# A change to a kernel

A Trainium2 kernel in raw Bass. Each change is traced through the code before it is run; then its result is given, and at the end why.

## The inputs

The reference program's inputs, by name, type and shape:

~~~text
x: float32 [6250, 256]
src: int32 [200000]
dst: int32 [200000]
L0_gnn_W: float32 [512, 256]
L0_gnn_b: float32 [256]
L0_mix_Wqkv: float32 [256, 768]
L0_mix_Wout: float32 [256, 256]
L0_mix_gamma: float32 [256]
L0_ffn_router_w: float32 [8, 256]
L0_ffn_w1: float32 [8, 256, 256]
L0_ffn_b1: float32 [8, 256]
L0_ffn_w2: float32 [8, 256, 256]
L0_ffn_b2: float32 [8, 256]
~~~

## The kernel

This version passes the check below. Parts that the changes do not touch are left out, as marked.

~~~python
from contextlib import ExitStack
import concourse.bass as bass
from concourse import mybir
F32 = mybir.dt.float32
F16 = mybir.dt.float16
I32 = mybir.dt.int32
U32 = mybir.dt.uint32
ALU = mybir.AluOpType
ACT = mybir.ActivationFunctionType
AX = mybir.AxisListType
P = 128
NODES = 6250
# ... lines 13 to 17 left out
EXPERTS = 8
# ... lines 19 to 23 left out
BLOCKS = -(-NODES // P)
LAST_ROWS = NODES - (BLOCKS - 1) * P
NODES_PAD = BLOCKS * P
EDGES_PER_NODE = EDGES // NODES
ZONE_TILES = 16
ZONE_NODES = ZONE_TILES * P // EDGES_PER_NODE
ZONE_BACK = (P - ZONE_NODES) // 2
TILES = BLOCKS * P * EDGES_PER_NODE // P
ZONES = TILES // ZONE_TILES
# ... lines 33 to 46 left out
MAIN_TILE = HEAD0_TILE + 2 * ZONE_TILES
TURN_TILES = 14 * ZONE_TILES
TURN_PERIODS = 8
TURNS = 5
LAST_PERIODS = BLOCKS - TURNS * TURN_PERIODS
LAST_TILES = TILES - MAIN_TILE - TURNS * TURN_TILES
LAG = 2
HI_ON_VECTOR = GROUPS - 2
IDX_CHUNK = TURN_TILES // 2
assert BLOCKS == GROUP * GROUPS == B1_BLOCKS * B1_TURNS + 1 == B2_BLOCKS * B2_TURNS + 1
assert B1_BLOCKS % 2 == 0 and B2_BLOCKS % KV_BUFS == 0
assert TILES % TURN_TILES == 0 and MAIN_TILE % RING == 0
# ... lines 59 to 68 left out
def b2_tiles(k):
    extra = 8
    count = [0] + [extra + (B2_TILES - extra) * n // B2_BLOCKS for n in range(1, B2_BLOCKS + 1)]
    return range(count[k], count[k + 1])
def steps(periods, tiles, rate):
    count = [min(tiles, int(rate * k)) for k in range(periods * EXPERTS)] + [tiles]
    return [(*divmod(k + LAG, EXPERTS), range(count[k], count[k + 1])) for k in range(periods * EXPERTS)]
TURN_STEPS = steps(TURN_PERIODS, TURN_TILES, TURN_TILES / (TURN_PERIODS * EXPERTS))
LAST_STEPS = steps(LAST_PERIODS, LAST_TILES, 3.75)[:-LAG]
def zones_ended(tiles):
    return [j // ZONE_TILES for j in tiles if j % ZONE_TILES == ZONE_TILES - 1]
def b1_order():
    order = []
    for k in range(B1_BLOCKS):
        order.append(("xn", k))
        order += [("zone", z) for z in zones_ended(b1_tiles(k))]
    return order
def b2_order():
    return [("zone", z) for k in range(B2_BLOCKS) for z in zones_ended(b2_tiles(k))]
def main_order(plan, heads):
    order = []
# ... lines 90 to 99 stand in the diff
        if e == EXPERTS - 1 and m in heads:
            order.append(("tokens", m + 1))
    return order
def stand_alone(engine, passed):
    engine.sem_inc(passed, 1)
class Uses:
    def __init__(self, base, order):
# ... lines 107 to 123 stand in the diff
    def __init__(self, number, half, parity):
        self.n, self.half, self.par = number, half, parity
# ... lines 126 to 131 stand in the diff
            return ctx.enter_context(nc.sbuf_tensor("sb_" + name, [rows, cols], dt))
        def bank(name):
            return ctx.enter_context(nc.psum_tensor("ps_" + name, [P, 512], F32))
        def sem(name):
            return ctx.enter_context(nc.semaphore(name))
        table = nc.dram_tensor("xn_table", [NODES_PAD, 2 * D], F16, kind="Internal").ap()
        xnt_dram = nc.dram_tensor("xn_transposed", [BLOCKS * P, D], F32, kind="Internal").ap()
        kv_dram = nc.dram_tensor("keys_values", [NODES_PAD, 2 * D], F32, kind="Internal").ap()
        zone_sum = [bank("zone0"), bank("zone1")]
        turned = bank("turned")
        proj = bank("proj")
        hidden = [bank("hidden0"), bank("hidden1")]
        expert = [bank("expert0"), bank("expert1")]
        kv_bank = [proj, hidden[0]]
        cst = sb("consts", C_COLS)
        eye = cst[:, C_EYE:C_EYE + P]
        head_mask = cst[:, C_MASK:C_MASK + P]
        iota_e = cst[:, C_IOTA:C_IOTA + EXPERTS]
        iota16 = sb("iota16", P, F16)
        shifted16 = sb("shifted16", 3 * P, F16)
        deg4 = sb("deg4", 4, F16)
# ... lines 153 to 160 left out
        router = sb("router", KC * EXPERTS)
        b1_col = sb("b1_col", EXPERTS * KC)
        b2_row = sb("b2_row", D, rows=EXPERTS)
        ring = sb("ring", RING * (2 * D + 1), F16)
        onehot = sb("onehot", OH_RING * P, F16)
        idx = sb("idx", TILES, I32)
        idx_now = sb("idx_now", TURN_TILES, I32)
        rel = sb("rel", TILES)
        rel_now = sb("rel_now", TURN_TILES)
        far = sb("far", TILES)
# ... lines 171 to 193 left out
        WE = EXPERTS * KC * D
        w1_sb = arena[:, 0:WE].rearrange("p (e k h) -> p e k h", e=EXPERTS, k=KC)
        w2_sb = arena[:, WE:2 * WE].rearrange("p (e k h) -> p e k h", e=EXPERTS, k=KC)
        def buf(tensor, n, first=0):
            return tensor[:, first + n * D:first + (n + 1) * D]
# ... lines 199 to 208 left out
        tokens = buf(arena, 14, late)
# ... lines 210 to 212 left out
        combine_t = stage[0:EXPERTS, 4 * D:4 * D + P]
# ... lines 214 to 249 left out
        logits = small[:, 136:144]
# ... lines 251 to 282 left out
        turn_filled, turn_read = sem("turn_filled"), sem("turn_read")
# ... lines 284 to 314 left out
        def _(sp):
# ... lines 316 to 324 left out
            loads = [
# ... lines 326 to 334 left out
                (b2_row[:, :], b2),
            ]
            assert len(loads) == WEIGHT_LOADS == 2 * (GROUPS - 2)
# ... lines 338 to 347 left out
            def store_block(b, k, use):
                sp.wait_ge(turn_read, use + 1)
# ... lines 350 to 352 left out
            def store_turn(i):
                uses = Uses(i * USES_B1 + BASE_B1, b1_order())
                for k in range(B1_BLOCKS):
                    store_block(i * B1_BLOCKS + k, k, uses["xn", k])
            turns_w1, turns_w2 = (-(-n * EXPERTS * KC // B1_BLOCKS) for n in (1, 2))
# ... lines 358 to 379 left out
            load_block(Block_(0, 0, 0))
            load_block(Block_(1, 0, 1))
# ... lines 382 to 388 left out
            def period(b, rows, load):
                if load:
# ... lines 391 to 393 left out
                    load_block(Block_(b.n + 2, b.half + 1, b.par))
                sp.wait_ge(expert_added, (b.n + 1) * EXPERTS + 2)
                sp.dma_start(out[bass.ds(b.n * P, rows), :],
                             out_sb[b.par][0:rows]).then_inc(out_stored[b.par], 16)
            with sp.Fori(0, TURNS) as s:
                for m in range(TURN_PERIODS):
                    period(block_at(s * TURN_PERIODS, s * (TURN_PERIODS // 2), m), P, True)
            first = TURNS * TURN_PERIODS
            for m in range(LAST_PERIODS):
                b = block_at(first, first // 2, m)
# ... lines 404 to 407 left out
        def _(pool):
            pool.iota(rel[:, :].bitcast(I32), [[ZONE_NODES, ZONES], [0, ZONE_TILES]], base=-ZONE_BACK,
# ... lines 410 to 435 left out
            with pool.Fori(0, TILES // TURN_TILES) as s:
                for j in range(TURN_TILES):
                    if j % IDX_CHUNK == 0:
                        pool.tensor_copy(idx_now[:, j:j + IDX_CHUNK],
                                         idx[:, bass.ds(s * TURN_TILES + j, IDX_CHUNK)]).then_inc(idx_copied, 1)
                        pool.wait_ge(idx_copied, s * (TURN_TILES // IDX_CHUNK) + j // IDX_CHUNK + 1)
                    if j % GATHERS_PER_WAIT == 0:
                        pool.wait_ge(tiles_used, s * TURN_TILES + j + GATHERS_PER_WAIT)
# ... lines 444 to 446 left out
        def _(pe):
# ... lines 448 to 450 left out
            def sum_tile(tile0, ring0, zone0, j):
# ... lines 452 to 454 left out
                first, last = j % ZONE_TILES == 0, j % ZONE_TILES == ZONE_TILES - 1
                if first:
                    pe.wait_ge(zone_copied, zone0 + j // ZONE_TILES + 1)
                pe.wait_ge(landed[j % RING], (ring0 + j // RING + 1) * 16)
                pe.wait_ge(onehot_made, tile0 + j + 1)
                pe.matmul(bank_[:, 0:D], oh, rows[:, 0:D], start=first, stop=False, skip_group_check=True)
                pe.matmul(bank_[:, 0:D + 1], oh, rows[:, D:2 * D + 1], start=False, stop=last,
                          skip_group_check=True).then_inc(tiles_used, 1)
            def turn(use, ins, width):
                pe.wait_ge(turn_read, use)
# ... lines 465 to 467 left out
            def turn_zone(uses, zone0, z):
                pe.wait_ge(zone_copied, zone0 + z + 3)
                turn(uses["zone", z], zone_sb[z % 2], D).then_inc(turn_filled, 1)
# ... lines 471 to 495 left out
            def transpose_xn(b, use):
                pe.wait_ge(xn_copied, b + 1)
                turn(use, xn_b, D).then_inc(turn_filled, 1)
            def keys_values(b, k, use):
                pe.wait_ge(turn_read, use + 1)
# ... lines 501 to 505 left out
            with pe.Fori(0, B1_TURNS) as i:
                uses = Uses(i * USES_B1 + BASE_B1, b1_order())
# ... lines 508 to 520 left out
            pe.wait_ge(turn_read, USE_KMAX_ROW + 1)
# ... lines 522 to 530 left out
            with pe.Fori(0, B2_TURNS) as i:
                uses = Uses(i * USES_B2 + BASE_B2, b2_order())
                tile0, zone0 = i * B2_TILES + B1_TURNS * B1_TILES, i * 2 + 2 * B1_TURNS
                for k in range(B2_BLOCKS):
                    for j in b2_tiles(k):
                        sum_tile(tile0, i + B1_TURNS, zone0, j)
                    add_context(i * B2_BLOCKS + k, k % KV_BUFS)
                    for z in zones_ended(b2_tiles(k)):
                        turn_zone(uses, zone0, z)
            def project(b):
                pe.wait_ge(xnt_landed[b.par], b.half * 16 + 16)
                if not b.first:
                    pe.wait_ge(proj_read, 2 * b.n)
                for c in range(KC):
                    mm = pe.matmul(proj[:, :], halves(xnt[b.par])[:, c, :], w_aq3[:, c, :],
                                   start=c == 0, stop=c == KC - 1)
                mm.then_inc(proj_filled, 1)
            def turn_q(b, use):
                pe.wait_ge(q_ready, b.n + 1)
                pe.wait_ge(sums_staged, b.n + 1)
                turn(use, q_soft, D)
                for n in range(4):
                    move = (n - 1) * ZONE_NODES - ZONE_BACK
# ... lines 554 to 561 stand in the diff
                              start=c == 0, stop=c == KC - 1, skip_group_check=True)
                for c in range(KC):
                    mm = pe.matmul(proj[:, D:2 * D], halves(q_turned[:, 0:D])[:, c, :], w_mix3[:, c, :],
                                   start=c == 0, stop=c == KC - 1, skip_group_check=True)
                mm.then_inc(proj_filled, 1)
            def turn_tokens(b, use):
                pe.wait_ge(tokens_ready, b.n + 1)
                turn(use, tokens, D).then_inc(turn_filled, 1)
            def route(b, use):
                pe.wait_ge(turn_read, use)
                for c in range(KC):
                    mm = pe.matmul(turned[:, 0:EXPERTS], halves(tokens_t[b.par])[:, c, :], router3[:, c, :],
                                   start=c == 0, stop=c == KC - 1, skip_group_check=True)
                mm.then_inc(turn_filled, 1)
            def turn_combine(b, use):
                pe.wait_ge(turn_read, use)
                pe.wait_ge(combine_made, b.n + 1)
                pe.transpose(turned[0:EXPERTS, 0:P], combine[b.par], eye).then_inc(turn_filled, 1)
            def add_b2(b, use):
                pe.wait_ge(turn_read, use)
                pe.matmul(turned[:, 0:D], combine_t, b2_row[:, :], start=True, stop=True,
                          skip_group_check=True).then_inc(turn_filled, 1)
            def up(b, e):
                pe.wait_ge(hidden_act, b.n * EXPERTS + e + 1)
                for j in range(KC):
                    for c in range(KC):
                        mm = pe.matmul(hidden[e % 2][:, j * P:(j + 1) * P],
                                       w1_sb[:, e, c, j * P:(j + 1) * P], halves(tokens_t[b.par])[:, c, :],
                                       start=c == 0, stop=c == KC - 1, skip_group_check=True)
                mm.then_inc(hidden_filled, 1)
            def down(n, e):
                pe.wait_ge(hidden_act, n + 3)
                pe.wait_ge(expert_added, n + 1)
                for c in range(KC):
# ... lines 596 to 626 stand in the diff
                    sum_tile(HEAD0_TILE, HEAD0_TILE // RING, HEAD0_TILE // ZONE_TILES, j)
            project(b0)
            add_context(BLOCKS - 1, 0, LAST_ROWS, True)
            sum_part(0)
            turn_q(b0, uses0["q", 0])
            pe.wait_ge(k_chain, 6)
            turn(uses0["context", 0], ctx_sb, D).then_inc(turn_filled, 1)
            sum_part(1)
            pe.wait_ge(turn_read, uses0["context", 0] + 1)
            pe.wait_ge(proj_read, 1)
            for c in range(KC):
                mm = pe.matmul(proj[:, c * D:(c + 1) * D], halves(ctx_t)[:, c, :], w_out3[:, c, :],
                               start=True, stop=True, skip_group_check=True)
            mm.then_inc(mix_filled, 1)
            turn_zone(uses0, HEAD0_TILE // ZONE_TILES, 0)
            pe.wait_ge(mix_ready, 1)
            mix(b0, uses0["q", 0])
# ... lines 644 to 663 stand in the diff
        @block.scalar
        def _(act):
            act.sem_inc(zone_copied, 2)
            act.sem_inc(hidden_act, 2)
            act.sem_inc(kv_copied, 2)
            for g in range(GROUPS):
                act.wait_ge(rstd_made, g + 1)
                for b in range(GROUP):
                    xb = xn_all[:, g * GROUP + b, :]
                    ins = act.activation(xb, xb, ACT.Identity, bias=shift7[g % 2][:, b:b + 1],
                                         scale=rstd7[g % 2][:, b:b + 1])
                ins.then_inc(xn_made, 1)
                if g >= HI_ON_VECTOR:
                    continue
                act.wait_ge(xn_made, g + 1)
                if g >= 2:
                    act.wait_ge(rows_stored[g % 2], 16 * (g // 2))
                act.activation(rows16_of(g)[:, :, 0:D], xn_all[:, g * GROUP:(g + 1) * GROUP, :],
                               ACT.Copy).then_inc(hi_made, 1)
            act.wait_ge(flag_made, 1)
            some_far = act.value_load(flag[0:1, 0:1], min_val=0, max_val=P * NODES_PAD)
# ... lines 685 to 690 left out
            def copy_zone(tile0, zone0, z):
                act.wait_ge(tiles_used, tile0 + (z + 1) * ZONE_TILES + RING)
                act.wait_ge(zone_added, zone0 + z + 1)
# ... lines 694 to 700 left out
            def copy_xnt(i, k, use):
                act.wait_ge(turn_filled, use + 1)
                act.wait_ge(xnt_stored[k % 2], kv_uses(i, k) * 16 + 16)
                act.activation(xnt_b[k % 2], turned[:, 0:D], ACT.Copy).then_inc(turn_read, 1)
# ... lines 705 to 711 left out
            with act.Fori(0, B1_TURNS) as i:
                uses = Uses(i * USES_B1 + BASE_B1, b1_order())
# ... lines 714 to 722 left out
                act.wait_ge(k_shifted, b + 1)
                act.activation(k_b[n][0:rows], k_b[n][0:rows], ACT.Exp).then_inc(k_exped, 1)
            with act.Fori(0, B2_TURNS) as i:
                for k in range(B2_BLOCKS):
                    exp_keys(i * B2_BLOCKS + k, k % KV_BUFS)
                    for z in zones_ended(b2_tiles(k)):
                        copy_zone(i * B2_TILES + B1_TURNS * B1_TILES, i * 2 + 2 * B1_TURNS, z)
            exp_keys(BLOCKS - 1, 0, LAST_ROWS)
            def exp_q(b):
                act.wait_ge(proj_read, 2 * b.n + 1)
                act.activation(q_soft, q_soft, ACT.Exp).then_inc(q_exped, 1)
            def copy_q(b, use):
                act.wait_ge(turn_filled, use + 1)
                act.activation(q_turned, turned[:, 0:D + 1], ACT.Copy).then_inc(turn_read, 1)
            def copy_tokens(b, use):
                act.wait_ge(turn_filled, use + 1)
                act.activation(tokens_t[b.par], turned[:, 0:D], ACT.Copy).then_inc(turn_read, 1)
            def gelu(b, e):
                act.wait_ge(hidden_filled, b.n * EXPERTS + e + 1)
                act.wait_ge(expert_filled, b.n * EXPERTS + e + 1)
                for j in range(KC):
# ... lines 744 to 750 stand in the diff
                    act.wait_ge(turn_filled, uses["combine", m] + 1)
                    act.activation(combine_t, turned[0:EXPERTS, 0:P], ACT.Copy).then_inc(turn_read, 1)
                gelu(b, e)
                if e == 0:
# ... lines 755 to 785 stand in the diff
            dve.sem_inc(zone_added, 2)
            dve.sem_inc(expert_added, 2)
            dve.sem_inc(pre_added, 1)
            class Chain:
                def __init__(self, done, before, links=0):
                    self.done, self.before, self.links = done, before, links
                def link(self, ins, meanwhile=None):
                    self.links += 1
                    ins.then_inc(self.done, 1)
                    if meanwhile:
                        next(meanwhile, None)
                    dve.wait_ge(self.done, self.before + self.links)
            def rsqrt(chain, v, y, h, bits, meanwhile=None):
                chain.link(dve.tensor_scalar(bits, v.bitcast(I32), 1, None, ALU.logical_shift_right), meanwhile)
                chain.link(dve.tensor_scalar(y.bitcast(I32), bits, -1.0, float(RSQRT_MAGIC), ALU.mult, ALU.add),
                           meanwhile)
                for _ in range(3):
                    chain.link(dve.tensor_tensor(h, v, y, ALU.mult), meanwhile)
                    chain.link(dve.scalar_tensor_tensor(out=h, in0=h, scalar=-0.5, in1=y, op0=ALU.mult,
                                                        op1=ALU.mult), meanwhile)
                    chain.link(dve.scalar_tensor_tensor(out=y, in0=h, scalar=1.5, in1=y, op0=ALU.add,
# ... lines 807 to 832 left out
            below, outside = (ring[:, :].bitcast(F32)[:, n * TILES:(n + 1) * TILES] for n in (0, 1))
# ... lines 834 to 888 left out
            dve.tensor_copy(small[0:1, 244:245], turned[0:1, 0:1]).then_inc(turn_read, 1)
            dve.wait_ge(turn_read, USE_FLAG + 1)
# ... lines 891 to 921 left out
            def add_zone(uses, zone0, z, zone_expr):
                dve.wait_ge(turn_filled, uses["zone", z] + 1)
                dve.wait_ge(zone_added, zone0 + z + 2)
                window = sums3[:, :, bass.ds(zone_expr * ZONE_NODES, P)]
                dve.tensor_tensor(window, turned3, window, ALU.add).then_inc(turn_read, 1)
                dve.tensor_copy(zone_deg[:, bass.ds(zone_expr + 1, 1)],
                                zone_sb[z % 2][:, D:D + 1]).then_inc(zone_added, 1)
            def copy_rel(tile0, tiles, copies):
                dve.wait_ge(onehot_made, tile0 + LEAD)
                dve.tensor_copy(rel_now[:, 0:tiles], rel[:, bass.ds(tile0 + LEAD, tiles)]).then_inc(rel_copied, 1)
# ... lines 932 to 941 left out
            with dve.Fori(0, B1_TURNS) as i:
                uses = Uses(i * USES_B1 + BASE_B1, b1_order())
# ... lines 944 to 957 left out
            dve.tensor_reduce(k_col, turned3, AX.X, ALU.max).then_inc(turn_read, 1)
            dve.wait_ge(turn_read, USE_KMAX_COL + 1)
# ... lines 960 to 963 left out
            dve.tensor_copy(k_max_row, turned[:, 0:D]).then_inc(turn_read, 1)
            dve.wait_ge(turn_read, USE_KMAX_ROW + 1)
# ... lines 966 to 969 left out
            with dve.Fori(0, B2_TURNS) as i:
                uses = Uses(i * USES_B2 + BASE_B2, b2_order())
                tile0, zone0 = i * B2_TILES + B1_TURNS * B1_TILES, i * 2 + 2 * B1_TURNS
                copy_rel(tile0, B2_TILES, i + B1_TURNS + 1)
                for k in range(B2_BLOCKS):
                    shift_keys(i * B2_BLOCKS + k, i * (B2_BLOCKS // KV_BUFS) + k // KV_BUFS, k % KV_BUFS)
                    for j in b2_tiles(k):
                        tile_onehot(tile0 + j + LEAD, rel_now[:, j:j + 1], (j + LEAD) % OH_RING)
                    for z in zones_ended(b2_tiles(k)):
                        add_zone(uses, zone0, z, zone0 + z)
            shift_keys(BLOCKS - 1, (BLOCKS - 1) // KV_BUFS, 0, LAST_ROWS)
            k_links = chain
            def split_projection(b):
                chain = Chain(q_chain, b.n * Q_LINKS)
                dve.wait_ge(proj_filled, 2 * b.n + 1)
                dve.tensor_tensor(self_part, proj[:, 0:D], bias_row[:, :], ALU.add)
                chain.link(dve.tensor_reduce(q_max, by_head(proj[:, D:2 * D]), AX.X, ALU.max))
                dve.tensor_tensor(by_head(q_soft), by_head(proj[:, D:2 * D]),
                                  q_max.unsqueeze(2).to_broadcast([P, HEADS, DH]),
                                  ALU.subtract).then_inc(proj_read, 1)
                assert chain.links == SPLIT_LINKS
# ... lines 991 to 996 left out
                                  q_sum.unsqueeze(2).to_broadcast([P, HEADS, DH]), ALU.mult).then_inc(q_ready, 1)
            def stage_sums(b):
                dve.wait_ge(zone_added, ZONES + 2 if isinstance(b.n, int) and b.n == BLOCKS - 1 else b.n * 2 + 5)
                if not b.first:
                    dve.wait_ge(proj_filled, b.n * 2)
                dve.tensor_copy(halves(gathered), sums3[:, :, bass.ds(b.n * P + ZONE_BACK, P)])
                dve.tensor_copy(deg4[:, :], zone_deg[:, bass.ds(b.n * 2, 4)]).then_inc(sums_staged, 1)
            def invert_degrees(b, use, meanwhile=None):
                chain = Chain(head_chain, b.n * HEAD_LINKS)
                dve.wait_ge(turn_read, use + 1)
                chain.link(dve.tensor_tensor(inv_deg, q_turned[:, D:D + 1], far_deg[:, bass.ds(b.n, 1)], ALU.add),
                           meanwhile)
                chain.link(dve.tensor_scalar(inv_deg, inv_deg, 1.0, None, ALU.max), meanwhile)
                chain.link(dve.reciprocal(inv_deg, inv_deg), meanwhile)
                return chain
            def take_parts(b, chain, meanwhile=None):
                dve.wait_ge(proj_filled, 2 * b.n + 2)
                dve.scalar_tensor_tensor(out=g_out, in0=proj[:, 0:D], scalar=inv_deg, in1=self_part,
                                         op0=ALU.mult, op1=ALU.add)
                chain.link(dve.bn_stats(st6, proj[:, D:2 * D]), meanwhile)
                stand_alone(dve, passed)
# ... lines 1018 to 1042 stand in the diff
            def start_output(b, chain):
                dve.wait_ge(tokens_ready, b.n + 1)
                dve.wait_ge(out_stored[b.par], b.half * 16 + 16)
                chain.link(dve.tensor_tensor(out_sb[b.par], x_mid, tokens, ALU.add))
                assert chain.links == HEAD_LINKS
            def pick(b, use, meanwhile):
                chain = Chain(route_chain, b.n * ROUTE_LINKS)
                dve.wait_ge(turn_filled, use + 1)
                dve.tensor_copy(logits, turned[:, 0:EXPERTS]).then_inc(turn_read, 1)
                dve.wait_ge(turn_read, use + 1)
                stand_alone(dve, passed)
                chain.link(dve.max(top8, logits), meanwhile)
                stand_alone(dve, passed)
                chain.link(dve.max_index(top_i, top8, logits), meanwhile)
                chain.link(dve.tensor_scalar(pick1, iota_e, top_i[:, 0:1], None, ALU.is_equal), meanwhile)
                chain.link(dve.scalar_tensor_tensor(out=rest, in0=pick1, scalar=-3.0e38, in1=logits,
                                                    op0=ALU.mult, op1=ALU.add), meanwhile)
                stand_alone(dve, passed)
                chain.link(dve.max(top8b, rest), meanwhile)
                dve.tensor_tensor(gap, top8[:, 0:1], top8b[:, 0:1], ALU.subtract).then_inc(gap_made, 1)
                chain.link(dve.max_index(top_ib, top8b, rest), meanwhile)
                chain.link(dve.tensor_scalar(pick2, iota_e, top_ib[:, 0:1], None, ALU.is_equal), meanwhile)
                assert chain.links == PICK_LINKS
            def weigh(b):
                chain = Chain(route_chain, b.n * ROUTE_LINKS, PICK_LINKS)
                dve.wait_ge(tanh_made, b.n + 1)
                dve.tensor_scalar(route1, tanh_gap, 0.5, 0.5, ALU.mult, ALU.add)
                chain.link(dve.tensor_scalar(route2, tanh_gap, -0.5, 0.5, ALU.mult, ALU.add))
                chain.link(dve.tensor_scalar(comb_part, pick1, route1, None, ALU.mult))
                dve.scalar_tensor_tensor(out=combine[b.par], in0=pick2, scalar=route2, in1=comb_part,
                                         op0=ALU.mult, op1=ALU.add).then_inc(combine_made, 1)
                assert chain.links == ROUTE_LINKS
                dve.wait_ge(combine_made, b.n + 1)
            def add_expert(n, e, par):
                dve.wait_ge(expert_filled, n + len(act_h) + 1)
                dve.wait_ge(expert_added, n + 2)
                dve.scalar_tensor_tensor(out=out_sb[par], in0=expert[e % 2][:, 0:D],
                                         scalar=combine[par][:, e:e + 1], in1=out_sb[par],
                                         op0=ALU.mult, op1=ALU.add).then_inc(expert_added, 1)
            def add_bias(b, use):
                dve.wait_ge(turn_filled, use + 1)
                dve.wait_ge(expert_added, b.n * EXPERTS + 3)
                dve.tensor_tensor(out_sb[b.par], turned[:, 0:D], out_sb[b.par], ALU.add).then_inc(turn_read, 1)
                dve.wait_ge(turn_read, use + 1)
            def onehots(tiles, tile0):
                for j in tiles:
# ... lines 1089 to 1111 stand in the diff
                        make_tokens(nxt, heads[m], meanwhile)
                    if e == 6:
                        start_output(nxt, heads[m])
                for _ in meanwhile:
# ... lines 1116 to 1124 stand in the diff
            split_projection(b0)
            meanwhile = onehots(HEAD0_PARTS[0], tile0)
            for _ in meanwhile:
                pass
            soften_q(b0)
            stage_sums(b0)
            meanwhile = onehots(HEAD0_PARTS[1], tile0)
            chain = k_links
            dve.wait_ge(context_summed, BLOCKS)
            for c in range(KC):
                ins = dve.reciprocal(ctx_scale[:, c:c + 1], expert[c][:, P:P + 1])
            chain.link(ins, meanwhile)
            chain.link(dve.tensor_scalar(ctx_scale, ctx_scale, SCALE, None, ALU.mult), meanwhile)
            for c in range(KC):
                ins = dve.scalar_tensor_tensor(out=halves(ctx_sb)[:, c, :], in0=expert[c][:, 0:P],
                                               scalar=ctx_scale[:, c:c + 1], in1=head_mask,
                                               op0=ALU.mult, op1=ALU.mult)
            chain.link(ins, meanwhile)
            dve.wait_ge(turn_filled, uses0["context", 0] + 1)
            dve.tensor_copy(ctx_t, turned[:, 0:D]).then_inc(turn_read, 1)
            for _ in meanwhile:
                pass
            dve.wait_ge(mix_filled, 1)
            dve.tensor_copy(w_mix[:, :], proj[:, :]).then_inc(mix_ready, 1)
            dve.wait_ge(mix_ready, 1)
            meanwhile = onehots(HEAD0_PARTS[2], tile0)
# ... lines 1151 to 1178 stand in the diff
def constants():
    import numpy as np
    c = np.zeros((P, C_COLS), np.float32)
    c[np.arange(P), C_EYE + np.arange(P)] = 1.0
    c[:, C_IOTA:C_IOTA + P] = np.arange(P)
    c[:, C_MASK:C_MASK + P] = np.kron(np.eye(P // DH), np.ones((DH, DH)))
    return c
def kernel(x, src, dst, L0_gnn_W, L0_gnn_b, L0_mix_Wqkv, L0_mix_Wout, L0_mix_gamma, L0_ffn_router_w,
           L0_ffn_w1, L0_ffn_b1, L0_ffn_w2, L0_ffn_b2):
    import numpy as np
    import concourse.bacc as bacc
    from concourse.bass_utils import run_bass_kernel_spmd
    x = np.asarray(x)
    src, dst = np.asarray(src), np.asarray(dst)
    spare = TILES * P - EDGES
    def by_tile(edges, filler):
        filled = np.concatenate([edges, np.full(spare, filler, edges.dtype)])
        return np.ascontiguousarray(filled.reshape(TILES, P).T)
    arrays = {
        "x": np.concatenate([x, np.repeat(x[-1:], NODES_PAD - NODES, axis=0)]),
        "src": by_tile(src, 0),
# ... lines 1200 to 1207 left out
        "b1t": np.ascontiguousarray(np.asarray(L0_ffn_b1).reshape(EXPERTS * KC, P).T),
        "w2": np.asarray(L0_ffn_w2),
        "b2": np.asarray(L0_ffn_b2),
# ... lines 1211 to 1219 left out
~~~

## The check

Each version is built for the chip and then run in the instruction-level simulator with its race detector on. The run must end, and the outputs must be finite and agree with the reference within bounds. A version can fail by a data race, a semaphore race, a deadlock, NaN or inf, wrong values, a read of memory that it has not written, or a refusal by the build. The simulator fills memory that was never written with NaN and refuses most reads of bytes that still belong to an earlier tile.

## Change 1, to the kernel above

~~~diff
--- before.py
+++ after.py
@@ -90,10 +90,10 @@
     for m, e, tiles in plan:
         if e == 0:
             order.append(("logits", m))
+        if e == 1 and m in heads:
+            order.append(("q", m + 1))
         if e == 2:
             order.append(("combine", m))
-            if m in heads:
-                order.append(("q", m + 1))
         if e == 3:
             order.append(("bias", m))
         order += [("zone", z) for z in zones_ended(tiles)]
@@ -107,17 +107,20 @@
         self.base, self.at, self.count = base, {name: n for n, name in enumerate(order)}, len(order)
     def __getitem__(self, name):
         return self.base + self.at[name]
+    def of_or_before(self, *name):
+        return self[name] if name in self.at else self.base - 1
 USES_B1 = len(b1_order())
 USES_B2 = len(b2_order())
-USES_TURN = len(main_order(TURN_STEPS, range(TURN_PERIODS)))
+USES_TURN = len(main_order(TURN_STEPS, range(TURN_PERIODS + 1)))
 USE_FLAG = 0
 BASE_B1 = 1
 USE_KMAX_COL = BASE_B1 + B1_TURNS * USES_B1 + 1
 USE_KMAX_ROW = USE_KMAX_COL + 1
 BASE_B2 = USE_KMAX_COL + 2
 BASE_HEAD0 = BASE_B2 + B2_TURNS * USES_B2
-HEAD0 = [("q", 0), ("context", 0), ("zone", 0), ("zone", 1), ("tokens", 0), ("logits", 0)]
+HEAD0 = [("q", 0), ("context", 0), ("zone", 0), ("zone", 1), ("tokens", 0), ("logits", 0), ("q", 1)]
 BASE_MAIN = BASE_HEAD0 + len(HEAD0)
+assert LAG == 2
 BASE_LAST = BASE_MAIN + TURNS * USES_TURN
 LAST_ORDER = main_order(LAST_STEPS, range(LAST_PERIODS - 1))
 class Block_:
@@ -126,6 +129,10 @@
         self.first = isinstance(number, int) and number == 0
 def block_at(first, first_half, m):
     return Block_(first + m, first_half + m // 2, m % 2)
+def last_blocks(m):
+    first = TURNS * TURN_PERIODS
+    blocks = [block_at(first, first // 2, m + n) for n in (0, 1, 2)]
+    return [b if b.n < BLOCKS else None for b in blocks]
 def gps_kernel(nc, x, src, dst, gnn_w, gnn_b, wqkv, wout, gamma, router_wt, w1, b1t, w2, b2, consts, out):
     with ExitStack() as ctx:
         def sb(name, cols, dt=F32, rows=P):
@@ -554,8 +561,8 @@
                     mm = pe.matmul(turned[:, D:D + 1], shifted16[:, P - move:2 * P - move], deg4[:, n:n + 1],
                                    start=n == 0, stop=n == 3, skip_group_check=True)
                 mm.then_inc(turn_filled, 1)
-            def mix(b, use):
-                pe.wait_ge(turn_read, use + 1)
+            def mix(b, q_use):
+                pe.wait_ge(turn_read, q_use + 1)
                 pe.wait_ge(proj_read, 2 * b.n + 1)
                 for c in range(KC):
                     pe.matmul(proj[:, 0:D], halves(gathered)[:, c, :], w_nb3[:, c, :],
@@ -596,31 +603,31 @@
                     mm = pe.matmul(expert[e % 2][:, 0:D], halves(act_h[e % len(act_h)])[:, c, :], w2_sb[:, e, c, :],
                                    start=c == 0, stop=c == KC - 1, skip_group_check=True)
                 mm.then_inc(expert_filled, 1)
-            def step(b, nxt, m, e, tiles, uses, tile0, ring0, zone0):
+            def step(b, nxt, after, m, e, tiles, uses, tile0, ring0, zone0):
                 for j in tiles:
                     sum_tile(tile0, ring0, zone0, j)
                 if e == 0:
                     pe.wait_ge(turn_read, uses["logits", m])
                     route(b, uses["logits", m])
                 if e == 2:
+                    if nxt:
+                        mix(nxt, uses.of_or_before("q", m + 1))
                     turn_combine(b, uses["combine", m])
                 if e == 3:
-                    if nxt:
-                        mix(nxt, uses["q", m + 1])
                     add_b2(b, uses["bias", m])
                 up(b, e)
-                if nxt:
-                    if e == 0:
-                        project(nxt)
-                    if e == 2:
-                        turn_q(nxt, uses["q", m + 1])
+                if e == 1 and nxt:
+                    turn_q(nxt, uses["q", m + 1])
                 if e >= LAG or not b.first:
                     down(b.n * EXPERTS + e - LAG, (e - LAG) % EXPERTS)
                 for z in zones_ended(tiles):
                     turn_zone(uses, zone0, z)
-                if e == EXPERTS - 1 and nxt:
-                    turn_tokens(nxt, uses["tokens", m + 1])
-            b0, b1 = Block_(0, 0, 0), Block_(1, 0, 1)
+                if e == EXPERTS - 1:
+                    if after:
+                        project(after)
+                    if nxt:
+                        turn_tokens(nxt, uses["tokens", m + 1])
+            b0, b1, b2 = Block_(0, 0, 0), Block_(1, 0, 1), Block_(2, 1, 0)
             uses0 = Uses(BASE_HEAD0, HEAD0)
             def sum_part(n):
                 for j in HEAD0_PARTS[n]:
@@ -644,20 +651,21 @@
             sum_part(2)
             turn_zone(uses0, HEAD0_TILE // ZONE_TILES, 1)
             turn_tokens(b0, uses0["tokens", 0])
+            project(b1)
             pe.wait_ge(experts_landed, 32)
             for e in range(LAG):
-                step(b0, b1, 0, e, range(0), uses0, 0, 0, 0)
+                step(b0, b1, b2, 0, e, range(0), uses0, 0, 0, 0)
             with pe.Fori(0, TURNS) as s:
                 uses = Uses(s * USES_TURN + BASE_MAIN, main_order(TURN_STEPS, range(TURN_PERIODS + 1)))
                 for m, e, tiles in TURN_STEPS:
-                    b, nxt = (block_at(s * TURN_PERIODS, s * (TURN_PERIODS // 2), n) for n in (m, m + 1))
-                    step(b, nxt, m, e, tiles, uses, s * TURN_TILES + MAIN_TILE,
+                    b, nxt, after = (block_at(s * TURN_PERIODS, s * (TURN_PERIODS // 2), m + n) for n in (0, 1, 2))
+                    step(b, nxt, after, m, e, tiles, uses, s * TURN_TILES + MAIN_TILE,
                          s * (TURN_TILES // RING) + MAIN_TILE // RING,
                          s * (TURN_TILES // ZONE_TILES) + MAIN_TILE // ZONE_TILES)
-            first, tile0 = TURNS * TURN_PERIODS, TILES - LAST_TILES
+            tile0 = TILES - LAST_TILES
             for m, e, tiles in LAST_STEPS:
-                b, nxt = (block_at(first, first // 2, n) for n in (m, m + 1))
-                step(b, nxt if nxt.n < BLOCKS else None, m, e, tiles, Uses(BASE_LAST, LAST_ORDER), tile0,
+                b, nxt, after = last_blocks(m)
+                step(b, nxt, after, m, e, tiles, Uses(BASE_LAST, LAST_ORDER), tile0,
                      tile0 // RING, tile0 // ZONE_TILES)
             for e in range(EXPERTS - LAG, EXPERTS):
                 down((BLOCKS - 1) * EXPERTS + e, e)
@@ -744,7 +752,7 @@
                     ins = act.activation(halves(act_h[e % len(act_h)])[:, j, :], hidden[e % 2][:, j * P:(j + 1) * P],
                                          ACT.Gelu, bias=b1_col[:, e * KC + j:e * KC + j + 1])
                 ins.then_inc(hidden_act, 1)
-            def step(b, nxt, m, e, tiles, uses, tile0, zone0):
+            def step(b, nxt, after, m, e, tiles, uses, tile0, zone0):
                 for z in zones_ended(tiles):
                     copy_zone(tile0, zone0, z)
                 if e == 2:
@@ -755,31 +763,32 @@
                     act.wait_ge(gap_made, b.n + 1)
                     act.activation(tanh_gap, gap, ACT.Tanh, scale=0.5).then_inc(tanh_made, 1)
                 if nxt:
-                    if e == 0:
-                        exp_q(nxt)
-                    if e == 2:
+                    if e == 1:
                         copy_q(nxt, uses["q", m + 1])
                     if e == EXPERTS - 1:
                         copy_tokens(nxt, uses["tokens", m + 1])
-            b0, b1 = Block_(0, 0, 0), Block_(1, 0, 1)
+                if e == EXPERTS - 1 and after:
+                    exp_q(after)
+            b0, b1, b2 = Block_(0, 0, 0), Block_(1, 0, 1), Block_(2, 1, 0)
             uses0 = Uses(BASE_HEAD0, HEAD0)
             exp_q(b0)
             copy_q(b0, uses0["q", 0])
             for z in (0, 1):
                 copy_zone(HEAD0_TILE, HEAD0_TILE // ZONE_TILES, z)
             copy_tokens(b0, uses0["tokens", 0])
+            exp_q(b1)
             for e in range(LAG):
-                step(b0, b1, 0, e, range(0), uses0, 0, 0)
+                step(b0, b1, b2, 0, e, range(0), uses0, 0, 0)
             with act.Fori(0, TURNS) as s:
                 uses = Uses(s * USES_TURN + BASE_MAIN, main_order(TURN_STEPS, range(TURN_PERIODS + 1)))
                 for m, e, tiles in TURN_STEPS:
-                    b, nxt = (block_at(s * TURN_PERIODS, s * (TURN_PERIODS // 2), n) for n in (m, m + 1))
-                    step(b, nxt, m, e, tiles, uses, s * TURN_TILES + MAIN_TILE,
+                    b, nxt, after = (block_at(s * TURN_PERIODS, s * (TURN_PERIODS // 2), m + n) for n in (0, 1, 2))
+                    step(b, nxt, after, m, e, tiles, uses, s * TURN_TILES + MAIN_TILE,
                          s * (TURN_TILES // ZONE_TILES) + MAIN_TILE // ZONE_TILES)
-            first, tile0 = TURNS * TURN_PERIODS, TILES - LAST_TILES
+            tile0 = TILES - LAST_TILES
             for m, e, tiles in LAST_STEPS:
-                b, nxt = (block_at(first, first // 2, n) for n in (m, m + 1))
-                step(b, nxt if nxt.n < BLOCKS else None, m, e, tiles, Uses(BASE_LAST, LAST_ORDER), tile0,
+                b, nxt, after = last_blocks(m)
+                step(b, nxt, after, m, e, tiles, Uses(BASE_LAST, LAST_ORDER), tile0,
                      tile0 // ZONE_TILES)
         @block.vector
         def _(dve):
@@ -1018,25 +1027,26 @@
                 chain.link(dve.bn_aggr(mv, st6), meanwhile)
                 dve.scalar_tensor_tensor(out=mixed, in0=proj[:, D:2 * D], scalar=mv[:, 0:1], in1=gamma_row[:, :],
                                          op0=ALU.subtract, op1=ALU.mult).then_inc(proj_read, 1)
+            def find_norms(b, chain, meanwhile=None):
                 chain.link(dve.tensor_scalar(g_out, g_out, 0.0, None, ALU.max), meanwhile)
                 chain.link(dve.tensor_tensor_reduce(g_square, g_out, g_out, 1.0, 0.0, ALU.mult, ALU.add,
                                                     sq_var[:, 0:1]), meanwhile)
                 chain.link(dve.tensor_scalar(sq_var[:, 1:2], mv[:, 1:2], LN_EPS, None, ALU.add), meanwhile)
-            def join_parts(b, chain, meanwhile=None):
                 rsqrt_scaled(chain, sq_var, inv_norms, h2, small_i[:, 24:26], meanwhile)
                 dve.tensor_scalar(inv_norms[:, 1:2], inv_norms[:, 1:2], RSQRT_UNSCALE, None, ALU.mult)
                 chain.link(dve.tensor_scalar(inv_norms[:, 0:1], inv_norms[:, 0:1], RSQRT_UNSCALE, 1.0 / NORM_FLOOR,
                                              ALU.mult, ALU.min), meanwhile)
+            def join_parts(b, chain, meanwhile=None):
                 dve.wait_ge(xin_landed[b.par], b.half * 16 + 16)
                 chain.link(dve.scalar_tensor_tensor(out=partly, in0=g_out, scalar=inv_norms[:, 0:1],
                                                     in1=x_in[b.par], op0=ALU.mult, op1=ALU.add), meanwhile)
                 chain.link(dve.scalar_tensor_tensor(out=x_mid, in0=mixed, scalar=inv_norms[:, 1:2], in1=partly,
                                                     op0=ALU.mult, op1=ALU.add), meanwhile)
-            def make_tokens(b, chain, meanwhile=None):
                 chain.link(dve.bn_stats(st6b, x_mid), meanwhile)
                 stand_alone(dve, passed)
                 chain.link(dve.bn_aggr(mvb, st6b), meanwhile)
                 chain.link(dve.tensor_scalar(var_b, mvb[:, 1:2], LN_EPS, None, ALU.add), meanwhile)
+            def make_tokens(b, chain, meanwhile=None):
                 rsqrt_scaled(chain, var_b, inv_b, h_b, small_i[:, 26:27], meanwhile)
                 chain.link(dve.tensor_scalar(inv_b, inv_b, RSQRT_UNSCALE, None, ALU.mult), meanwhile)
                 dve.tensor_scalar(tokens, x_mid, mvb[:, 0:1], inv_b, ALU.subtract, ALU.mult).then_inc(tokens_ready, 1)
@@ -1089,23 +1099,24 @@
                     if not isinstance(tile0, int) or tile0 + j + LEAD < TILES:
                         tile_onehot(tile0 + j + LEAD, rel_now[:, j:j + 1], (j + LEAD) % OH_RING)
                         yield
-            def step(b, nxt, m, e, tiles, uses, tile0, zone0, heads):
+            def step(b, nxt, after, m, e, tiles, uses, tile0, zone0, heads):
                 meanwhile = onehots(tiles, tile0)
                 if e == 0:
                     pick(b, uses["logits", m], meanwhile)
                 if e == 1:
+                    if nxt:
+                        stage_sums(nxt)
                     weigh(b)
                 if e == 3:
                     add_bias(b, uses["bias", m])
                 if nxt:
                     if e == 0:
-                        split_projection(nxt)
-                    if e == 1:
                         soften_q(nxt)
-                        stage_sums(nxt)
+                    if e == 2:
+                        heads[m] = invert_degrees(nxt, uses.of_or_before("q", m + 1), meanwhile)
+                        take_parts(nxt, heads[m], meanwhile)
                     if e == 3:
-                        heads[m] = invert_degrees(nxt, uses["q", m + 1], meanwhile)
-                        take_parts(nxt, heads[m], meanwhile)
+                        find_norms(nxt, heads[m], meanwhile)
                     if e == 4:
                         join_parts(nxt, heads[m], meanwhile)
                     if e == 5:
@@ -1116,9 +1127,11 @@
                     pass
                 if e >= LAG or not b.first:
                     add_expert(b.n * EXPERTS + e - LAG, (e - LAG) % EXPERTS, b.par if e >= LAG else 1 - b.par)
+                if e == EXPERTS - 1 and after:
+                    split_projection(after)
                 for z in zones_ended(tiles):
                     add_zone(uses, zone0, z, zone0 + z)
-            b0, b1 = Block_(0, 0, 0), Block_(1, 0, 1)
+            b0, b1, b2 = Block_(0, 0, 0), Block_(1, 0, 1), Block_(2, 1, 0)
             uses0 = Uses(BASE_HEAD0, HEAD0)
             tile0, zone0 = HEAD0_TILE, HEAD0_TILE // ZONE_TILES
             copy_rel(tile0, MAIN_TILE - HEAD0_TILE, B1_TURNS + B2_TURNS + 1)
@@ -1151,28 +1164,30 @@
             add_zone(uses0, zone0, 0, zone0)
             chain = invert_degrees(b0, uses0["q", 0], meanwhile)
             take_parts(b0, chain, meanwhile)
+            find_norms(b0, chain, meanwhile)
             join_parts(b0, chain, meanwhile)
             for _ in meanwhile:
                 pass
             add_zone(uses0, zone0, 1, zone0 + 1)
             make_tokens(b0, chain)
             start_output(b0, chain)
+            split_projection(b1)
             heads = {}
             for e in range(LAG):
-                step(b0, b1, 0, e, range(0), uses0, 0, 0, heads)
+                step(b0, b1, b2, 0, e, range(0), uses0, 0, 0, heads)
             with dve.Fori(0, TURNS) as s:
                 uses = Uses(s * USES_TURN + BASE_MAIN, main_order(TURN_STEPS, range(TURN_PERIODS + 1)))
                 tile0 = s * TURN_TILES + MAIN_TILE
                 zone0 = s * (TURN_TILES // ZONE_TILES) + MAIN_TILE // ZONE_TILES
                 copy_rel(tile0, TURN_TILES, s + B1_TURNS + B2_TURNS + 2)
                 for m, e, tiles in TURN_STEPS:
-                    b, nxt = (block_at(s * TURN_PERIODS, s * (TURN_PERIODS // 2), n) for n in (m, m + 1))
-                    step(b, nxt, m, e, tiles, uses, tile0, zone0, heads)
-            first, tile0 = TURNS * TURN_PERIODS, TILES - LAST_TILES
+                    b, nxt, after = (block_at(s * TURN_PERIODS, s * (TURN_PERIODS // 2), m + n) for n in (0, 1, 2))
+                    step(b, nxt, after, m, e, tiles, uses, tile0, zone0, heads)
+            tile0 = TILES - LAST_TILES
             copy_rel(tile0, LAST_TILES - LEAD, B1_TURNS + B2_TURNS + TURNS + 2)
             for m, e, tiles in LAST_STEPS:
-                b, nxt = (block_at(first, first // 2, n) for n in (m, m + 1))
-                step(b, nxt if nxt.n < BLOCKS else None, m, e, tiles, Uses(BASE_LAST, LAST_ORDER), tile0,
+                b, nxt, after = last_blocks(m)
+                step(b, nxt, after, m, e, tiles, Uses(BASE_LAST, LAST_ORDER), tile0,
                      tile0 // ZONE_TILES, heads)
             for e in range(EXPERTS - LAG, EXPERTS):
                 add_expert((BLOCKS - 1) * EXPERTS + e, e, (BLOCKS - 1) % 2)
~~~

### Trace

1. Hunks in order.
   - `main_order`: "q" moves from e==2, after combine, to e==1.
   - `Uses.of_or_before`: new. `USES_TURN` is counted with `range(TURN_PERIODS + 1)`, and HEAD0 gains `("q", 1)`.
   - `last_blocks`: new.
   - PE `mix`: renamed argument. PE `step`: mix at e==2, turn_q at e==1, `project(after)` at e==7, and `project(b1)` in the head. These touch proj, turned, q_soft, gathered, proj_filled and turn_filled.
   - ACT: copy_q at e==1, `exp_q(after)` at e==7, `exp_q(b1)` in the head.
   - DVE: `find_norms` is split off, and three links move from make_tokens to join_parts. soften_q goes to e==0, stage_sums ahead of weigh at e==1, invert/take_parts to e==2, find_norms to e==3, split_projection(after) to e==7.

2. Turn numbering inside a loop turn. TURN_STEPS holds `divmod(k + LAG, EXPERTS)`, so it runs (0,2)…(7,7),(8,0),(8,1). Under the new order, heads 0..8 give "q" at (1,1)…(8,1), eight of them, named ("q",2)…("q",9). "tokens" appears at m=0..7. Every engine builds `Uses` with `range(TURN_PERIODS + 1)`, and `USES_TURN` now uses the same range, so the base stride equals the order's length. With the old range the (8,1) q would be missing from the stride; the hunk covers it.

3. Is ("q",1) missed? At (0,2) `mix(nxt, uses.of_or_before("q", 1))` finds no such name and takes `base - 1`. For the first turn that is BASE_MAIN-1, HEAD0's last entry, `("q", 1)`: exact. For later turns the previous turn's last step is k=63, tiles int(3.5*63)=220 to 223. Tile 223 ends zone 13, so the last use is a zone and q is base-2. The wait `turn_read >= base` is then one stronger than needed. Can it hang? The zone is read by DVE `add_zone` at the end of step (8,1), before DVE enters (0,2). PE fills it at the end of its own (8,1). It is met, and it includes ACT's copy_q. LAST starts at (0,2) too, with the same case at BASE_LAST.

4. Fill order against `main_order`. PE e==1 does turn_q after `up` and before turn_zone; order: q, then zones. PE e==2 does combine, then zones. e==7: zones, project (no turned use), turn_tokens; order: zones, tokens. The head runs logits 0 at e==0 and q 1 at e==1 with `range(0)` tiles. All agree.

5. proj counts. Order on PE: project(0)→1, mix(0)→2, project(1)→3 in the head, mix(1)→4 at (b0,e2), project(2)→5 at (b0,e7). `project(b)` waits `proj_read, 2 * b.n`: for b1 that is 2, given by split(0) and take_parts(0); for b2 it is 4, and take_parts(b1) at e==2 gives the fourth. Does anything still read proj after that increment? `find_norms` uses g_out, mv and sq_var, not proj; the increment rides on take_parts' last proj read. No bank conflict. The head's w_out product in proj is read before `mix_ready`, which precedes mix(b0).

6. Could e==7 lock up? PE: sums, up, down(5), turn_zone, project(after), turn_tokens. DVE: add_expert(5), split(after), add_zone. Split waits for project; project waits for take_parts' read and xnt_landed, not for add_zone. turn_tokens waits for add_zone's turn_read, which follows split on DVE. ACT: copy_zone, gelu, copy_tokens, exp_q(after); exp_q waits only for split. At most four tiles a step means one zone a step, so no second turn_zone stands ahead of project. There is no cycle.

7. xnt loads come earlier now. SP's `period` loads b+2 after period b-1's store, which waits `expert_added` for all of block b-1. That is DVE's add_expert in period b, e==1. `project(b+2)` is PE in period b, e==7, later. Block 2 is loaded by period 0, half 1 parity 0: wait 32, the second load on that semaphore. The two waits before the load are left out. The load itself has not moved, and the readers it must follow, project(b) and join_parts(b), do not come later than before.

8. q_soft. split(after) writes it at e==7 after `proj_filled >= 2n+1`, which PE raises in project(after), issued after turn_q(nxt) at e==1. The tensor engine page of the Trainium skill says matmuls start and complete in program order, so turn_q's read is over. ACT exp_q(after) waits `2 * b.n + 1` on proj_read, which rides on the q_soft write; soften_q is at the next e==0 and turn_q waits q_ready at e==1. The waits at the start of soften_q are left out and not moved within it.

9. e==1 and e==2 waits. PE turn_q needs q_ready (DVE e==0) and sums_staged (DVE e==1, first thing). stage_sums' `zone_added` need is `b.n * 2 + 5`; it stood in DVE's e==1 before the add_zone of that step, and still does, so the same zones are added by then. Block 48's ZONES+2 likewise. Its guard on gathered and deg4, `proj_filled, b.n * 2`, is the earlier block's mix, after that block's turn_q. ACT copy_q follows gelu(1), whose hidden_filled PE raises before turn_q. PE's mix at e==2 then needs copy_q; DVE take_parts needs mix; mix needs only DVE work already issued, since one-hots for these tiles were made LEAD ahead. Later at e==2, add_expert needs down(0), past turn_combine, whose combine_made came at e==1.

10. q_turned is overwritten by copy_q(nxt) while DVE's invert_degrees reads its last column. copy_q waits turn_filled from turn_q, which waits q_ready from soften_q(nxt), issued on DVE after the previous block's chain had waited on that read. Closed.

11. Chains. The head links run 3, then bn_stats, bn_aggr, then max, square, var, rsqrt, and so on: same instructions and sequence, only cut elsewhere, so HEAD_LINKS still holds. q_chain: split0, soften0, split1, soften1, split2: monotone. `stand_alone` still sits between each bn_stats and bn_aggr. heads[m] is set at e==2 and used to e==6 in the same turn; (8,0) and (8,1) do not touch it.

12. Moved or longer lives: self_part now spans e==7 to the next e==2; mixed and g_out span e==2 to e==4. Most of their addresses are left out; on the printed lines only the owners write them, on DVE in order. `tokens` is read by PE after project(after) while split writes; tokens is its own `buf(arena, 14, late)`, and whether self_part shares it cannot be read here.

13. Ends. `last_blocks(m)` gives None for after at m≥7 and for nxt at m=8. LAST_ORDER's heads 0..7 match. The last turn's e==7 projects up to block 32+7+2=41, and LAST (0,7) projects 42: no gap, no repeat. `after.par` uses (m+2)%2, and the half grows by one: consistent.

14. Weighing: no fault follows from the printed lines. The riskiest new access is project(after) writing proj at e==7, closed by `pe.wait_ge(proj_read, 2 * b.n)`; next is `of_or_before`, closed by the base-1 use being q itself or a later zone. The residual risk is an unseen overlap of self_part with a buffer live at e==7 to e==0. The forecast is a pass.

Verdict before the run: it passes the check (chance of passing: 83 in 100).

### Result

The version passed the check.

## Why change 1 passed

A near version failed with a data race:

~~~text
PsumBankConflict: PSUM bank conflict (core 0): Activation READ(ps_turned) and the earlier DVE READ(ps_turned) both use PSUM bank 2, partitions 0-31, and nothing orders them: the earlier instruction is DVE instruction #1531 and engine Activation is only synchronized with DVE instructions through #1521.
Prior Instruction I-13728 : DVE TensorTensor out=[dt.float32@sb_sums_set:R[DVE_tmp_13733][[12800, 128], [6400, 2], [1, 128]]] in=[dt.float32@ps_turned_set:[[512, 128], [1, 256]], dt.float32@sb_sums_set:R[DVE_tmp_13733][[12800, 128], [6400, 2], [1, 128]]] op=AluOpType.add  update:S[turn_read]++1
[cut]
~~~

From that version to this one:

~~~diff
--- before.py
+++ after.py
@@ -112,5 +112,5 @@
 USES_B1 = len(b1_order())
 USES_B2 = len(b2_order())
-USES_TURN = len(main_order(TURN_STEPS, range(TURN_PERIODS)))
+USES_TURN = len(main_order(TURN_STEPS, range(TURN_PERIODS + 1)))
 USE_FLAG = 0
 BASE_B1 = 1
~~~

The easiest place to break is the numbering of `turned` uses across loop turns. TURN_STEPS runs from (0,2) to (8,1). With "q" moved to `e == 1`, its places in a turn are (1,1) to (8,1), and the eighth has m = 8. Every engine names its uses with `main_order(TURN_STEPS, range(TURN_PERIODS + 1))`, which holds that q, so the stride must too: `USES_TURN = len(main_order(TURN_STEPS, range(TURN_PERIODS + 1)))`.

The near version counts with `range(TURN_PERIODS)`, seven q's. Each later turn's base is then one lower per turn passed, and `BASE_LAST` is five low. From the second turn, ACT's `turn_filled` wait for a copy is met by an earlier fill than its own. A turn ends with a zone, so ACT's first copy, the combine, can start while `add_zone` still reads that zone. This is likely the pair: the message shows the DVE add from `ps_turned` into `sb_sums` unordered with an Activation read of bank 2, partitions 0-31, where `turned[0:EXPERTS, 0:P]` lies.

The rule, from the message and the PSUM page, is that two engines' accesses to one bank and quadrant must be ordered, reads included. Before the change q sat at `e == 2`, m = 0 to 7, so both ranges counted eight.

On a chip. No chip run of this version is shown, and a pass in the simulator leaves that open.

The trace in hindsight. The forecast was right. Step 2 decided it: it counted eight q's, the last at (8,1), and saw that the old range would leave that one out of the stride. Step 3 adds that the turn's last use is zone 13, likely the read that the near version's message shows on DVE. Step 7's opening, that the xnt loads come earlier, is wrong, as its own "The load itself has not moved" shows: what comes earlier is `project`, which reads them. Step 9's one-hots "made LEAD ahead" rested on a value that is not printed, as did step 12 on the addresses of `self_part` and `tokens`. The pass settles for the simulator the open doubt of step 12, an overlap with `self_part`, and step 7's left-out waits before the load.

To carry over. When a use of a shared buffer moves to another step of a software-pipelined loop, recount the uses per turn and check that the constant stride is computed from the same order that the loop body indexes.
